# A change to a kernel

A Trainium2 kernel in raw Bass. Each change is traced through the code before it is run; then its result is given, and at the end why.

## The inputs

The reference program's inputs, by name, type and shape:

~~~text
L0_attn_x: float32 [4, 1024, 128]
L0_attn_wq: float32 [1024, 128]
L0_attn_wk: float32 [1024, 128]
L0_attn_wv: float32 [1024, 128]
L0_attn_wo: float32 [128, 1024]
L0_ffn_lin0_w: float32 [128, 128]
L0_ffn_lin0_b: float32 [128]
L0_ffn_swi1_w1: float32 [128, 128]
L0_ffn_swi1_b1: float32 [128]
L0_ffn_swi1_w2: float32 [128, 128]
L0_ffn_swi1_b2: float32 [128]
L0_ffn_gate_w: float32 [8, 128]
L0_ffn_exp_w1: float32 [8, 128, 128]
L0_ffn_exp_w3: float32 [8, 128, 128]
L0_ffn_exp_w2: float32 [8, 128, 128]
L0_ffn_sh_w1: float32 [128, 256]
L0_ffn_sh_w3: float32 [128, 256]
L0_ffn_sh_w2: float32 [256, 128]
L0_ffn_lin1_w: float32 [128, 128]
L0_ffn_lin1_b: float32 [128]
L0_ffn_swi2_w1: float32 [128, 128]
L0_ffn_swi2_b1: float32 [128]
L0_ffn_swi2_w2: float32 [128, 128]
L0_ffn_swi2_b2: float32 [128]
~~~

## The kernel

This version passes the check below. Parts that the changes do not touch are left out, as marked.

~~~python
from contextlib import ExitStack
import numpy as np
import concourse.bass as bass
from concourse import mybir
F32 = mybir.dt.float32
F16 = mybir.dt.float16
BF16 = mybir.dt.bfloat16
ALU = mybir.AluOpType
ACT = mybir.ActivationFunctionType
AX = mybir.AxisListType
P = 128
B, T, D = 4, 1024, 128
HEADS, HD = 16, 64
HALF = HD // 2
GH = P // HALF
GROUPS = HEADS // GH
TT = T // P
NT = B * TT
CH = GH * HD // P
BANK = 512
SCALE = float(HD) ** -0.5
EPS = 1e-5
NEG = -1.0e30
MSCALE = 64.0
VW = 2 * HD + 2
E, TOPK, H = 8, 4, 128
SH = 2 * H
UNITS = [(j, max(j * P, half * BANK), (half + 1) * BANK - max(j * P, half * BANK))
         for half in range(T // BANK) for j in range((half + 1) * BANK // P)]
NU = len(UNITS)
SU = NU * GH
PAIR_END = {max(i for i, (j, c, w) in enumerate(UNITS) if j == 2 * q + 1 and c <= (2 * q + 1) * P < c + w): q
            for q in range(TT // 2)}
MAXP = [(t, c, min(BANK, (t + 1) * P - c)) for t in range(TT) for c in range(0, (t + 1) * P, BANK)]
LO_LAG = 1
LAG = 3
NP_ = 5
ROPE_LAG = 3
NAUX = 3
def plan(slots, near, far):
    at = {}
    def put(slot, step, item):
        at.setdefault((slot, step), []).append((slot,) + item)
    for s in slots:
        w = s >= 0
        if s > 0:
            for k, item in enumerate([("tr", 1, 0), ("tr", 1, 1), ("wo", 0), ("wo", 1)]):
                put(s, 3 + k, item)
        if s in far:
            for r in range(4):
                for half in range(2):
                    put(s, w * (1 + 10 * r + half), ("qk", r // 2, r % 2, half))
        if s in near:
            for tp in range(TT // 2):
                put(s, w * (11 + 10 * tp), ("v", tp))
            for h in range(GH):
                for k in range(len(MAXP)):
                    put(s, w * (8 + (h * len(MAXP) + k) * 3 // 4), ("mx", h, k))
            put(s, w * 44, ("mt",))
        if s >= 0:
            put(s, 2 * NU + 5, ("tr", 0, 0))
            put(s, 2 * NU + 7, ("tr", 0, 1))
    if slots[-1] == GROUPS - 1:
        for item in [("tr", 1, 0), ("tr", 1, 1), ("wo", 0), ("wo", 1)]:
            put(GROUPS, 4, item)
    steps = []
    number = {}
    for s in slots:
        for u in range(SU if s >= 0 else 1):
            steps.append((s, u))
    if slots[-1] == GROUPS - 1:
        steps += [(GROUPS, u) for u in range(5)]
    for key in steps:
        for item in at.get(key, []):
            number[item] = len(number)
    assert sum(len(v) for v in at.values()) == len(number)
    return steps, at, number
def lo_on_pool(u):
    return u % 3 == 0
class Box:
    pass
class Counts:
    def __init__(self):
        self.pool, self.dve = [], []
        p = d = 0
        for k in range(SU * GROUPS):
            if lo_on_pool(k % SU):
                p += 1
            else:
                d += 1
            self.pool.append(p)
            self.dve.append(d)
COUNTS = Counts()
def attention_block(nc, M, S, b, slots, near, far):
    steps, at, number = plan(slots, near, far)
    first = slots[0]
    def loads(s):
        return sum(x in near for x in slots if x <= s)
    def ropes(s):
        return sum(x in far for x in slots if x < s)
    def bank(item):
        return number[item] % NAUX
    def taken(eng, item):
        eng.wait_ge(S.aux_free[bank(item)], number[item] // NAUX + 1)
    def ready(eng, item):
        eng.wait_ge(S.aux_ready, number[item] + 1)
    def free(item):
        return S.aux_free[bank(item)]
    def parts(U):
        return U // SU, (U % SU) // NU, U % NU
    def wait_lo(eng, U):
        if lo_on_pool(U % SU):
            eng.wait_ge(S.lo_pool, COUNTS.pool[U])
        else:
            eng.wait_ge(S.lo_dve, COUNTS.dve[U])
    last_unit = SU * len(slots) - 1 if slots[0] >= 0 else -1
    def pairs_at(s, u):
        U = SU * s + u - LAG
        if s >= 0 and 0 <= U <= last_unit and U % NU in PAIR_END:
            return [(U, 4 * (U // NU) + PAIR_END[U % NU])]
        return []
    with nc.Block() as blk:
        @blk.tensor
        def _(pe):
            def scores(U):
                s, h, u = parts(U)
                j, c, w = UNITS[u]
                p = s % 2
                if u == 0 and h == 0 and s > 0:
                    pe.wait_ge(S.row_max_in, 16 * s)
                    pe.wait_ge(S.far_in, 32 * s)
                if U >= 2:
                    pe.wait_ge(S.exp_done, U - 1)
                diagonal = c == j * P
                out = M.psS[:, U % 2, 0:w]
                nc.tensor.matmul(out, M.K1[:, p, h, j * P:(j + 1) * P], M.Q1[:, p, h, c:c + w],
                                 start=True, stop=False)
                mm = nc.tensor.matmul(out, M.K2[0:HD + 1, p, h, j * P:(j + 1) * P],
                                      M.Q2[0:HD + 1, p, h, c:c + w], start=False, stop=not diagonal)
                if diagonal:
                    mm = nc.tensor.matmul(out[:, 0:P], M.ident16[:], M.maskT[:], start=False, stop=True)
                mm.then_inc(S.scores_ready, 1)
            def weighted(U):
                s, h, u = parts(U)
                j, c, w = UNITS[u]
                wait_lo(pe, U)
                for k in range(w // P):
                    t = c // P + k
                    n = 4 * (U // NU) + t // 2
                    first = j == 0 and t % 2 == 0
                    if first and n >= 3:
                        pe.wait_ge(S.out_added, n - 2)
                    O = M.psO[:, n % 3, 256 * (t % 2):256 * (t % 2) + 2 * HD + 1]
                    nc.tensor.matmul(O, M.Phi[:, U % NP_, k * P:(k + 1) * P], M.V[:, s % 2, j, h, 0:2 * HD + 1],
                                     start=first, stop=False, skip_group_check=True)
                    mm = nc.tensor.matmul(O[:, HD:2 * HD + 1], M.Plo[:, U % NP_, k * P:(k + 1) * P],
                                          M.V[:, s % 2, j, h, HD:2 * HD + 1],
                                          start=False, stop=j == t, skip_group_check=True)
                mm.then_inc(S.weighted_done, 1)
            def side(item):
                s, kind, *a = item
                X = M.psX[:, bank(item), :]
                g = (s + (2 if kind == "qk" else 1)) % GROUPS
                p = (s + 1) % 2
                if number[item] >= NAUX:
                    pe.wait_ge(S.aux_free[bank(item)], number[item] // NAUX)
                if kind == "qk":
                    which, n, half = a
                    if s == GROUPS - 2 and which == 0 and n == 0 and half == 0:
                        pe.wait_ge(S.xq_in, 16)
                    cols = (2 * g + half) * P
                    w = M.wkq[:, which]
                    for k, (wi, xi) in enumerate([(0, 0), (0, 1), (1, 0)]):
                        mm = nc.tensor.matmul(X, w[:, wi, cols:cols + P], M.xq[:, xi, n * BANK:(n + 1) * BANK],
                                              start=k == 0, stop=k == 2)
                elif kind == "v":
                    if s == GROUPS - 1 and a[0] == 0:
                        pe.wait_ge(S.xv_in, 16)
                    for k in range(2):
                        t = 2 * a[0] + k
                        for i, (wi, xi) in enumerate([(0, 0), (1, 0), (0, 1)]):
                            mm = nc.tensor.matmul(X[:, k * 256:(k + 1) * 256], M.xv[:, xi, t * P:(t + 1) * P],
                                                  M.wv[:, wi, g * 256:(g + 1) * 256],
                                                  start=i == 0, stop=i == 2)
                elif kind == "mx":
                    h, k = a
                    t, c, w = MAXP[k]
                    if k == 0 and h % 2 == 0:
                        pe.wait_ge(S.near_in[h // 2], 48 * loads(s))
                    diagonal = c + w == (t + 1) * P
                    mm = nc.tensor.matmul(X[:, 0:w], M.Q1[:, p, h, t * P:(t + 1) * P], M.K1[:, p, h, c:c + w],
                                          start=True, stop=not diagonal)
                    if diagonal:
                        mm = nc.tensor.matmul(X[:, w - P:w], M.ident16[:], M.maskN[:], start=False, stop=True)
                elif kind == "mt":
                    pe.wait_ge(S.row_max, loads(s))
                    mm = nc.tensor.transpose(X[0:GH * TT, 0:P], M.rmax[:], M.ident[:])
                elif kind == "tr":
                    c, half = a
                    own = s - 1 if c == 1 else s
                    if half == 0:
                        pe.wait_ge(S.out_scaled, 4 * (GH * own + 2 * (c + 1)))
                    for k in range(4):
                        mm = nc.tensor.transpose(X[:, k * P:(k + 1) * P],
                                                 M.On[:, 4 * half + k, c * P:(c + 1) * P], M.ident[:])
                elif kind == "wo":
                    half = a[0]
                    og = s - 1
                    taken(pe, (og, "tr", 0, half))
                    taken(pe, (s, "tr", 1, half))
                    for k in range(4):
                        for c in range(CH):
                            t = 4 * half + k
                            mm = nc.tensor.matmul(X[:, k * P:(k + 1) * P], M.OT[:, c, t * P:(t + 1) * P],
                                                  M.wo[:, CH * og + c, :], start=c == 0, stop=c == CH - 1)
                mm.then_inc(S.aux_ready, 1)
            for s, u in steps:
                U = SU * s + u
                if 0 <= U <= last_unit:
                    scores(U)
                for item in at.get((s, u), []) if s < GROUPS else []:
                    side(item)
                if s >= 0 and 0 <= U - LAG <= last_unit:
                    weighted(U - LAG)
                for item in at.get((s, u), []) if s == GROUPS else []:
                    side(item)
        @blk.scalar
        def _(act):
            def exps(U):
                w = UNITS[U % NU][2]
                act.wait_ge(S.scores_ready, U + 1)
                if U >= NP_:
                    wait_lo(act, U - NP_)
                    act.wait_ge(S.weighted_done, U - NP_ + 1)
                nc.scalar.activation(M.P32[:, U % NP_, 0:w], M.psS[:, U % 2, 0:w], ACT.Exp, scale=SCALE)
                nc.scalar.activation(M.Phi[:, U % NP_, 0:w], M.psS[:, U % 2, 0:w], ACT.Exp,
                                     scale=SCALE).then_inc(S.exp_done, 1)
            def side(item):
                s, kind, *a = item
                X = M.psX[:, bank(item), :]
# ... lines 241 to 265 left out
            def out_lo(Uw, n):
                O = M.psO[:, n % 3, :].rearrange("p (t c) -> p t c", t=2)
                act.wait_ge(S.weighted_done, Uw + 1)
                if n >= 2:
                    act.wait_ge(S.out_added, n - 1)
                nc.scalar.copy(M.Olo[:, n % 2], O[:, :, 0:HD]).then_inc(S.out_lo, 1)
            for s, u in steps:
                U = SU * s + u
# ... lines 274 to 288 left out
        def _(dve):
            def low(U):
                w = UNITS[U % NU][2]
                dve.wait_ge(S.exp_done, U + 1)
                nc.vector.tensor_tensor(M.Plo[:, U % NP_, 0:w], M.P32[:, U % NP_, 0:w], M.Phi[:, U % NP_, 0:w],
                                        ALU.subtract).then_inc(S.lo_dve, 1)
            def side(item):
                s, kind, *a = item
                X = M.psX[:, bank(item), :]
# ... lines 298 to 338 left out
            def out_add(Uw, n):
                O = M.psO[:, n % 3, :].rearrange("p (t c) -> p t c", t=2)
                dve.wait_ge(S.out_lo, n + 1)
                if n >= 2:
                    dve.wait_ge(S.out_scaled, n - 1)
                nc.vector.reciprocal(M.rsum[:, n % 2, :, :], O[:, :, 2 * HD:2 * HD + 1])
                nc.vector.tensor_tensor(M.Osum[:, n % 2], O[:, :, HD:2 * HD], M.Olo[:, n % 2],
                                        ALU.add).then_inc(S.out_added, 1)
            for s, u in steps:
                U = SU * s + u - LO_LAG
# ... lines 349 to 357 left out
        def _(pool):
            def low(U):
                w = UNITS[U % NU][2]
                pool.wait_ge(S.exp_done, U + 1)
                nc.gpsimd.tensor_tensor(M.Plo[:, U % NP_, 0:w], M.P32[:, U % NP_, 0:w], M.Phi[:, U % NP_, 0:w],
                                        ALU.subtract).then_inc(S.lo_pool, 1)
            def rotate(item, second):
# ... lines 365 to 381 left out
            def out_scale(n):
                head = n // 4
                h, q = head % GH, n % 4
                pool.wait_ge(S.out_added, n + 1)
                own = head // GH
                if q == 0 and h % 2 == 0 and own > 0:
                    ready(pool, (own - 1, "tr", 0, 1) if h == 0 else (own, "tr", 1, 1))
                nc.gpsimd.tensor_tensor(M.On[:, 2 * q:2 * q + 2, h * HD:(h + 1) * HD], M.Osum[:, n % 2],
                                        M.rsum[:, n % 2].to_broadcast([P, 2, HD]),
                                        ALU.mult).then_inc(S.out_scaled, 1)
            for s, u in steps:
                U = SU * s + u - LO_LAG
# ... lines 394 to 422 left out
            def send(s, which):
                way, sent = (M.q_way, S.q_out) if which else (M.k_way, S.k_out)
                sp.wait_ge(S.rope_lo, 4 * ropes(s) + 2 * which + 2)
                if which == 0 and loads(s) > 0:
                    for i in range(2):
                        sp.wait_ge(S.near_in[i], 48 * loads(s))
                    sp.wait_ge(S.far_in, 32 * loads(s))
                for h in range(GH):
                    sp.dma_start(way[:, :, h, :].rearrange("k f n -> f k n"),
                                 M.HL[h * HALF:(h + 1) * HALF, which, :, :]).then_inc(sent, 16)
# ... lines 433 to 453 left out
def block_end(nc, S):
    nc.sync.sem_clear(range(S.first, S.last + 1))
    nc.all_engine_barrier()
def load_block(nc, I, M, S, stack, sb, ps):
# ... lines 458 to 466 left out
    NB = NT * P // BANK
# ... lines 468 to 526 left out
        def _(act):
            act.wait_ge(S.var_ready, 1)
            nc.scalar.activation(std[:], std[:], ACT.Sqrt).then_inc(S.std_ready, 1)
            for k in range(NB):
                act.wait_ge(S.turned, k + 1)
                nc.scalar.copy(xT[:, 0, k * BANK:(k + 1) * BANK], psT[:, k % 2, :]).then_inc(S.split_hi, 1)
            act.wait_ge(S.w_in, 48)
            for k, dst in enumerate((M.wkq[:, 0], M.wkq[:, 1], M.wv)):
                nc.scalar.copy(dst[:, 0, :], w32[:, k, :]).then_inc(S.split_hi, 1)
        @blk.tensor
        def _(pe):
            pe.wait_ge(S.consts, 2)
            for k in range(NB):
                pe.wait_ge(S.norm_ready, 4 * k + 4)
                if k >= 2:
                    pe.wait_ge(S.split_lo, k - 1)
                for i in range(4):
                    mm = nc.tensor.transpose(psT[:, k % 2, i * P:(i + 1) * P], xn[:, 4 * k + i, :], M.ident[:])
                mm.then_inc(S.turned, 1)
# ... lines 546 to 549 left out
        def _(dve):
            nc.vector.memset(M.K2[HD:HD + 1], MSCALE)
            nc.vector.memset(M.V[:, :, :, :, 2 * HD:2 * HD + 1].rearrange("p a t h o -> p (a t h) o"), 1.0)
            nc.vector.memset(M.pmax[:], 3.0e38)
        @blk.sync
        def _(sp):
            sp.dma_start(M.xq[:], M.x_way[:, :, 0:T]).then_inc(S.xq_in, 16)
            sp.dma_start(M.xv[:], M.x_way[:, :, 0:T]).then_inc(S.xv_in, 16)
            sp.wait_ge(S.xq_in, 16)
            sp.wait_ge(S.xv_in, 16)
    block_end(nc, S)
def phase_attention(nc, I, M, S, sb, ps):
    with ExitStack() as stack:
# ... lines 563 to 576 left out
        M.V = sb(stack, "V", [P, 2, TT, GH, VW], F16)
        M.P32 = sb(stack, "P32", [P, NP_, BANK], F32)
        M.Phi = sb(stack, "Phi", [P, NP_, BANK], F16)
        M.Plo = sb(stack, "Plo", [P, NP_, BANK], F16)
        M.R4 = sb(stack, "R4", [P, 4, BANK], F32)
        M.R = sb(stack, "R", [P, 2, BANK], F32)
# ... lines 583 to 651 left out
        def _(act):
            for i in range(2):
                act.wait_ge(S.var_ready, i + 1)
                nc.scalar.activation(std[:, i], std[:, i], ACT.Sqrt).then_inc(S.std_ready, 1)
            for k in range(NT // 4):
                act.wait_ge(S.turned, k + 1)
                nc.scalar.copy(M.zT[:, k * BANK:(k + 1) * BANK], psT[:, k % 2, :]).then_inc(S.turned_out, 1)
        @blk.gpsimd
        def _(pool):
            pool.wait_ge(S.x_load[0], 16)
            for t in range(NT):
                pool.wait_ge(S.step_a, t + 1)
                nc.gpsimd.tensor_tensor(M.x1[:, t, :], M.x1[:, t, :], zn[:, t, :], ALU.add).then_inc(S.norm_ready, 1)
        @blk.tensor
        def _(pe):
            for k in range(NT // 4):
                pe.wait_ge(S.step_a, NT + 4 * k + 4)
                if k >= 2:
                    pe.wait_ge(S.turned_out, k - 1)
                for i in range(4):
                    mm = nc.tensor.transpose(psT[:, k % 2, i * P:(i + 1) * P], zn[:, 4 * k + i, :], M.ident[:])
                mm.then_inc(S.turned, 1)
    block_end(nc, S)
def front_block(nc, M, S, stack, sb, ps):
# ... lines 676 to 687 left out
    NB = NT * P // BANK
    TB = BANK // P
# ... lines 690 to 730 left out
        def _(pool):
            nc.gpsimd.affine_select(out=M.tri[:], in_=M.tri[:], compare_op=ALU.is_ge, fill=0.0, base=-1,
                                    pattern=[[1, E], [-1, E]], channel_multiplier=0).then_inc(S.consts, 1)
# ... lines 734 to 743 left out
            def then(ins):
                done[0] += 1
                ins.then_inc(S.step_g, 1)
                dve.wait_ge(S.step_g, done[0])
            def wide(ap):
                return ap.to_broadcast([P, NT, E])
# ... lines 750 to 770 left out
def expert_block(nc, M, S, R, i):
    TB = BANK // P
    NC = SH // H
    work = [(k, c) for k in range(2) for c in [*range(E, E + NC), *range(E)]]
    W = len(work)
# ... lines 776 to 778 left out
            def hidden(n):
                k, c = work[n]
                if n >= 2:
                    pe.wait_ge(S.step_b, n - 1)
                x = M.h1T[:, bass.ds((2 * i + k) * BANK, BANK)]
                nc.tensor.matmul(R.psG[:, n % 2, :], M.w1[:, c, :], x, start=True, stop=True).then_inc(S.step_a, 1)
                nc.tensor.matmul(R.psU[:, n % 2, :], M.w3[:, c, :], x, start=True, stop=True).then_inc(S.step_a, 1)
# ... lines 786 to 805 left out
        def _(act):
            for n in range(W):
                act.wait_ge(S.step_a, 2 * n + 1)
                if n >= 2:
                    act.wait_ge(S.step_b, n - 1)
                nc.scalar.activation(R.sg[:, n % 2, :], R.psG[:, n % 2, :], ACT.Silu).then_inc(S.step_e, 1)
        @blk.vector
        def _(dve):
            def gated(n):
                dve.wait_ge(S.step_e, n + 1)
                dve.wait_ge(S.step_a, 2 * n + 2)
                o = n - 4 - (n - 4) // (E + NC) * (NC - 1) - (NC - 1)
                if n >= 4:
                    dve.wait_ge(S.step_d, max(o, 0) + 1)
                nc.vector.tensor_tensor(R.hid[:, n % 4, :], R.psU[:, n % 2, :], R.sg[:, n % 2, :],
                                        ALU.mult).then_inc(S.step_b, 1)
# ... lines 822 to 847 left out
def back_block(nc, M, S, stack, sb, ps, out):
# ... lines 849 to 862 left out
    NB = NT * P // BANK
    TB = BANK // P
# ... lines 865 to 953 left out
        def _(pool):
            for t in range(NT):
                pool.wait_ge(S.split_hi, t + 1)
                nc.gpsimd.tensor_tensor(M.x1[:, t, :], M.x1[:, t, :], hn[:, t, :], ALU.add).then_inc(S.split_lo, 1)
        @blk.sync
        def _(sp):
            for k in range(NB):
                sp.wait_ge(S.split_lo, TB * (k + 1))
                sp.dma_start(out_tiles[:, TB * k:TB * k + TB, :], M.x1[:, TB * k:TB * k + TB, :]).then_inc(S.stored, 16)
            sp.wait_ge(S.stored, 16 * NB)
def phase_ffn(nc, I, M, S, sb, ps, out):
    with ExitStack() as stack:
# ... lines 966 to 981 left out
        with ExitStack() as temps:
            R = Box()
# ... lines 984 to 993 left out
def build(nc, I, out):
    with ExitStack() as top:
        numbers = []
        def sem(name):
            x = top.enter_context(nc.semaphore(name))
            numbers.append(x.num)
            return x
        def sb(stack, name, shape, dt):
            return stack.enter_context(nc.sbuf_tensor(name, shape, dt))
        def ps(stack, name, shape, dt):
            return stack.enter_context(nc.psum_tensor(name, shape, dt))
        S = Box()
# ... lines 1006 to 1049 left out
        M = Box()
        M.ident = sb(top, "ident", [P, P], F32)
        M.y = sb(top, "y", [P, NT, D], F32)
        M.x_way = nc.dram_tensor("x_way", (P, 2, NT * P), F16, kind="Internal").ap()
        M.k_way = nc.dram_tensor("k_way", (4, HALF, GH, T), F16, kind="Internal").ap()
        M.q_way = nc.dram_tensor("q_way", (4, HALF, GH, T), F16, kind="Internal").ap()
        phase_attention(nc, I, M, S, sb, ps)
        phase_ffn(nc, I, M, S, sb, ps, out)
def rotary_table():
    inv = np.float32(1.0) / np.float32(10000.0) ** (np.arange(0, HD, 2, dtype=np.float32) / np.float32(HD))
    angle = np.outer(np.arange(T, dtype=np.float32), inv.astype(np.float32)).astype(np.float32)
    cos, sin = np.cos(angle).astype(np.float32), np.sin(angle).astype(np.float32)
    return (np.ascontiguousarray(np.tile(cos.T, (GH, 1))), np.ascontiguousarray(np.tile(sin.T, (GH, 1))))
def by_halves(w):
    w = w.reshape(GROUPS, GH, 2, HALF, D).transpose(4, 0, 2, 1, 3)
    return np.ascontiguousarray(w.reshape(D, HEADS * HD))
def kernel(**inputs):
# ... lines 1067 to 1078 left out
    I = {name: nc.dram_tensor(f"in_{name}", v.shape, mybir.dt.from_np(v.dtype), kind="ExternalInput").ap()
         for name, v in laid.items()}
    out = nc.dram_tensor("out", (B, T, D), F32, kind="ExternalOutput").ap()
# ... lines 1082 to 1085 left out
~~~

## The check

Each version is built for the chip and then run in the instruction-level simulator with its race detector on. The run must end, and the outputs must be finite and agree with the reference within bounds. A version can fail by a data race, a semaphore race, a deadlock, NaN or inf, wrong values, a read of memory that it has not written, or a refusal by the build. The simulator fills memory that was never written with NaN and refuses most reads of bytes that still belong to an earlier tile.

## Change 1, to the kernel above

~~~diff
--- before.py
+++ after.py
@@ -33,8 +33,8 @@
             for q in range(TT // 2)}
 MAXP = [(t, c, min(BANK, (t + 1) * P - c)) for t in range(TT) for c in range(0, (t + 1) * P, BANK)]
 LO_LAG = 1
-LAG = 3
-NP_ = 5
+LAG = 4
+NP_ = 6
 ROPE_LAG = 3
 NAUX = 3
 def plan(slots, near, far):
~~~

### Trace

1. The diff has one hunk with two constants. `LAG` goes from 3 to 4, which affects `weighted(U - LAG)` on the tensor queue and the pair list in `pairs_at`, hence `out_lo`, `out_add` and `out_scale`. `NP_` goes from 5 to 6, which affects the slots of `M.P32`, `M.Phi` and `M.Plo` and the reuse waits in `exps`. The step numbers inside `plan` are literals and do not move.

2. Constants: HALF = 32, GH = 4, GROUPS = 4, TT = 8. `UNITS` has 4 entries for half 0 and 8 for half 1, so NU = 12 and SU = 48. For q = 3, `PAIR_END` asks for j = 7; that is unit 11 with c = 896, w = 128. Pair q = 3 of each head therefore ends at the head's last unit. `PAIR_END` for q = 0 is unit 1 and for q = 1 unit 3; q = 2 (j = 5, c = 640) is unit 9.

3. Space: one more slot adds 512·4 = 2048 bytes for `P32` and 1024 each for `Phi` and `Plo`, 4096 bytes per partition. Several allocations of phase_attention are left out, so the total cannot be formed. A build refusal is not supported by printed lines.

4. Is slot reuse still protected? `exps(6)` writes slot 0, last used by unit 0. It waits `wait_lo(act, 0)` and `weighted_done >= 1`. `weighted(0)` is issued at U = 4. At U = 50, slot 2 was unit 44's, and the wait is `weighted_done >= 45`; `weighted(44)` is issued at U = 48. For the last unit, 191, slot 5 was unit 185's; the wait is 186. The reads by `weighted` and by the two `low` functions use the same `U % NP_`. The reuse is closed by `act.wait_ge(S.weighted_done, U - NP_ + 1)`.

5. Can the scores and exps stall each other at the larger lag? `scores(U)` waits `exp_done >= U - 1`, so exp U-2 is needed. That exp needs `weighted(U - 8)`, issued at step U-4. At U = 8, exp 6 needs `weighted(0)`, issued at step 4. No cycle arises here.

6. Do the output banks keep up? `weighted` for the first write of n >= 3 waits `out_added >= n - 2`, meaning pair n-3 added. For n = 3 the first write is unit 4 (j = 0, t = 6), and pair 0 ended at unit 1. `out_lo` for it needs only `weighted_done >= 2`. The tensor queue has passed that unit, so this wait closes.

7. Now the transposes of finished heads. Chunk 0 of a slot sits at `2 * NU + 5` = 29. Its wait for s = 0 is `out_scaled >= 4 * (0 + 2)` = 8, so pairs 0 to 7 are needed. Pair 7 ends at unit 23, and `weighted(23)` is issued at U = 27, before step 29. This one holds.

8. Chunk 1 is placed by `put(s, 3 + k, item)` with k = 0 for `("tr", 1, 0)`, so at step (1, 3). In `side`, `own = s - 1` = 0 and c = 1, so the wait is `out_scaled >= 4 * (4 * 0 + 2 * 2)` = 16. That needs pair 15 scaled, with n = 15 ending at unit 47.
The chain is: `out_scale(15)` waits `out_added >= 16`; `out_add` waits `out_lo >= 16`; `out_lo(47, 15)` does `act.wait_ge(S.weighted_done, Uw + 1)`, which is 48.

9. When does the tensor queue issue `weighted(47)`? U - 4 = 47 gives U = 51 = 48·1 + 3, the same step (1, 3). The loop body there runs `scores(51)`, then the items because `s < GROUPS`, then `weighted(U - LAG)`. So `side((1, "tr", 1, 0))` stands ahead of `weighted(47)` on one queue. At that point only units 0 to 46 have been issued, so `weighted_done` can reach 47 at most and `out_scaled` 15.
With LAG = 3, `weighted(47)` came at U = 50, step (1, 2), one step ahead of the transpose; that explains why the old constant worked.

10. Could another increment meet either wait? The printed increment of `weighted_done` is one per `weighted`, and of `out_scaled` one per `out_scale(n)`. The factor 4 per head in the waits matches four pairs per head. Also, step (1, 3) exists: `last_unit = SU * len(slots) - 1` with units numbered from SU·s, and the tail for slot GROUPS, imply slots 0 to 3. The call itself is in left-out lines of phase_attention.

11. The tail: slot GROUPS runs items after `weighted`, at u = 4. The last unit 191 is issued at U = 195, u = 3, and five steps exist. The tail would be fine, but it is never reached.

12. The vector and gpsimd queues take their pairs through `pairs_at`, which moved with `LAG`; no earlier race is visible there. The first fault is the cycle at step (1, 3): the tensor queue waits for `out_scaled` 16, which needs its own later `weighted(47)`. It is met on every schedule, before any output. A hang is the forecast; the unseen space total is the only rival.

Verdict before the run: it deadlocks (chance of passing: 3 in 100).

### Result

The version deadlocked.

~~~text
DeadlockException: Deadlock detected!
simulate(): machine quiescent with 32 timeline(s) still parked — deadlock:
  core 0 I-1672: parked on SemWait { wait: SyncWait { sync_type: semaphore, id: 107, ant_name: Some("out_scaled"), wait_mode: sem_ge_imm, wait_value: Some(16), wait_reg: None }, receive_overhead_ns: 29 }
  core 0 I-4299: parked on SemWait { wait: SyncWait { sync_type: semaphore, id: 108, ant_name: Some("aux_ready"), wait_mode: sem_ge_imm, wait_value: Some(66), wait_reg: None }, receive_overhead_ns: 8 }
  core 0 I-5520: parked on SemWait { wait: SyncWait { sync_type: semaphore, id: 105, ant_name: Some("out_lo"), wait_mode: sem_ge_imm, wait_value: Some(16), wait_reg: None }, receive_overhead_ns: 11 }
  core 0 I-6433: parked on SemWait { wait: SyncWait { sync_type: semaphore, id: 106, ant_
~~~

## Trying a fix

Step 9 found it: `out_scaled` 16 is the tensor queue's wait in `("tr", 1, 0)`, `out_lo` 16 the vector queue's in `out_add`; `aux_ready` 66 likely awaits that transpose. The message is cut afterwards. The slot-start items must follow `LAG`; reordering the loop would move every item.

~~~diff
--- before.py
+++ after.py
@@ -46,5 +46,5 @@
         if s > 0:
             for k, item in enumerate([("tr", 1, 0), ("tr", 1, 1), ("wo", 0), ("wo", 1)]):
-                put(s, 3 + k, item)
+                put(s, LAG + k, item)
         if s in far:
             for r in range(4):
~~~

`weighted(47)` is now issued at step (1, 3), and the transpose follows at (1, 4), one step behind as in the passing kernel. The four items take steps 4 to 7, still between `qk` at 2 and `mx` at 8, so `number` and the bank rotation keep their order. Chunk 0 and the tail already leave room. Reaching simulation shows that the space fits. The left-out queue loops remain the risk. Chance of passing: 91 in 100.

The patched version passed the check.

The pass confirms that moving the four items one step later cures the cycle in the simulator; the patched version was not run on a chip. It keeps both constants and gives up one step of earliness for those transposes and `wo` products. "would move every item" is false: slot `GROUPS` items already follow `weighted`. The `aux_ready` wait of 66 fits that transpose: by `plan` it is item 65 if the slots are 0 to 3, slot 0 is in `near` and slots 0 and 1 are in `far`; the call that gives those lists is left out. The literals `2 * NU + 5` and `range(5)` hold only up to `LAG` 5.

## Why change 1 failed

A wait for a count is satisfiable only if no increment that it counts depends on work issued later on the waiting queue. This follows from the code and the Trainium skill (the TensorE page): matmuls start and complete in program order, and only weight loads are pulled ahead. Before the change, one step of distance protected the transpose. The skill's page on debugging hangs lists unsatisfiable semaphore waits as a cause, so a chip would hang too (not run).

The trace in hindsight. The forecast of a deadlock was right. Steps 8 and 9 decided it, and they hold. Step 3's open space total is settled, because the failing version was built and reached the simulator, and the patched version keeps `NP_ = 6`. Step 10's slots 0 to 3 were inferred from printed lines, since the call is left out; step 12's remark on `pairs_at` in the vector and gpsimd queues rested on left-out lines and does not carry the finding.

To carry over. When a software-pipeline lag grows while other items keep literal step numbers, compute for each such item the step at which the last unit it waits for is now issued on the same queue. If that step is later than the item's, the wait can never be met; if the two steps are equal, it can be met only if that unit is issued ahead of the item inside the loop body.
